# A change to a kernel

A Trainium2 kernel in Tile for eight cores. Each change is traced through the code before it is run; then its result is given, and at the end why.

## The inputs

From the reference program:

~~~python
kernel_name = 'mk_cond_seq_d2_seqx_r4_4bc551'
~~~

The reference program's inputs, by name, type and shape, before any split over the cores:

~~~text
x: bfloat16 [2, 1024, 288]
cond_1152: bfloat16 [2, 288]
L0_cond_W_qkv: bfloat16 [288, 864]
L0_cond_b_qkv: bfloat16 [864]
L0_cond_W_proj: bfloat16 [288, 288]
L0_cond_b_proj: bfloat16 [288]
L0_cond_W_fc1: bfloat16 [288, 1152]
L0_cond_b_fc1: bfloat16 [1152]
L0_cond_W_fc2: bfloat16 [1152, 288]
L0_cond_b_fc2: bfloat16 [288]
L0_cond_W_ada: bfloat16 [288, 1728]
L0_cond_b_ada: bfloat16 [1728]
L1_cond_qkv_w: bfloat16 [288, 864]
L1_cond_qkv_b: bfloat16 [864]
L1_cond_proj_w: bfloat16 [288, 288]
L1_cond_proj_b: bfloat16 [288]
L1_cond_fc1_w: bfloat16 [288, 1152]
L1_cond_fc1_b: bfloat16 [1152]
L1_cond_fc2_w: bfloat16 [1152, 288]
L1_cond_fc2_b: bfloat16 [288]
L1_cond_ada_w: bfloat16 [288, 1728]
L1_cond_ada_b: bfloat16 [1728]
~~~

## The kernel

This version passes the check below.

~~~python
from contextlib import ExitStack
import concourse.bass as bass
from concourse import mybir
BF = mybir.dt.bfloat16
F32 = mybir.dt.float32
HF = mybir.dt.float16
I32 = mybir.dt.int32
ACT = mybir.ActivationFunctionType
ALU = mybir.AluOpType
AX = mybir.AxisListType
ENGINES = {mybir.EngineType.PE, mybir.EngineType.Activation, mybir.EngineType.DVE}
P = 128
C, H, D, FF = 288, 16, 18, 1152
BIG = 32768.0
DIAG = (0, 1)
SCALE = D ** -0.5
SHIFT = 45.0
SHIFT1 = 128.0
RSQRT_MAGIC = 1594948968.0
RC2 = 0.375 ** 0.4
NAMES = [
    dict(qkv=("L0_cond_W_qkv", "L0_cond_b_qkv"), proj=("L0_cond_W_proj", "L0_cond_b_proj"),
         fc1=("L0_cond_W_fc1", "L0_cond_b_fc1"), fc2=("L0_cond_W_fc2", "L0_cond_b_fc2"),
         ada=("L0_cond_W_ada", "L0_cond_b_ada")),
    dict(qkv=("L1_cond_qkv_w", "L1_cond_qkv_b"), proj=("L1_cond_proj_w", "L1_cond_proj_b"),
         fc1=("L1_cond_fc1_w", "L1_cond_fc1_b"), fc2=("L1_cond_fc2_w", "L1_cond_fc2_b"),
         ada=("L1_cond_ada_w", "L1_cond_ada_b")),
]
def input_shard_spec():
    return {"x": ("core_a", None, None), "cond_1152": ("core_a", None)}
def kk(k):
    return 97 if k == 2 else 96
def interleave(*streams):
    done = [None] * len(streams)
    live = list(enumerate(streams))
    while live:
        for i, g in list(live):
            try:
                next(g)
            except StopIteration as e:
                done[i] = e.value
                live.remove((i, g))
    return done
def kernel(tc, ins, outs):
    nc = tc.nc
    x_d, out_d = ins["x"], outs[0]
    pid = nc.partition_id()
    c4 = pid % 4
    b2 = pid // 4
    rg = [list(range(8))]
    with ExitStack() as es:
        cp = es.enter_context(tc.sbuf_pool(name="const", bufs=1))
        wk = es.enter_context(tc.sbuf_pool(name="work", bufs=2))
        pp = es.enter_context(tc.sbuf_pool(name="pexp", bufs=4))
        psS = es.enter_context(tc.psum_pool(name="psS", bufs=2))
        psO = es.enter_context(tc.psum_pool(name="psO", bufs=2))
        psM = es.enter_context(tc.psum_pool(name="psM", bufs=2))
        dr = es.enter_context(tc.tile_pool(name="dram", bufs=1, space=bass.MemoryType.DRAM))
        def ct(shape, dt, name):
            return cp.tile(shape, dt, name=name)
        def mtile(shape, dt=F32):
            return psM.tile(shape, dt, name="m", tag="m")
        scr = ct([1, 1], F32, "scr")
        nc.vector.memset(scr[:], 0.0)
        cT = ct([97, 3], BF, "cT")
        nc.sync.dma_start(out=cT[0:96, :], in_=ins["cond_1152"][0, :].rearrange("(k p) -> p k", p=96),
                          allow_slow_non_contiguous=True)
        xb = ct([P, 8, C], BF, "xb")
        for n in range(2):
            src = x_d[0, bass.ds(c4 * 256 + n * 128, 128), :].rearrange("(G t) d -> t G d", G=8)
            nc.sync.dma_start(out=xb[:, n, :], in_=src)
        wada_m = [None, None]
        wada_r = [None, None]
        wqkv = [None, None]
        wfc1 = [None, None]
        wfc2 = [None, None]
        bfc2 = [None, None]
        def wload(name, bias, lo, hi, tag, eng):
            t = ct([97, 3, hi - lo], BF, tag)
            eng.dma_start(out=t[0:96, :, :], in_=ins[name][:, lo:hi].rearrange("(k p) n -> p k n", p=96))
            eng.dma_start(out=t[96:97, 2, :], in_=ins[bias][lo:hi].unsqueeze(0))
            return t
        wada_m[0] = wload(*NAMES[0]["ada"], 0, 2 * C, "wadam0", nc.scalar)
        nc.scalar.activation(out=scr[:], in_=scr[:], func=ACT.Exp)
        for q in range(1, 4):
            off = ((c4 + q) % 4) * 256
            nc.sync.dma_start(out=xb[:, 2 * q:2 * q + 2, :],
                              in_=x_d[0, bass.ds(off, 256), :].rearrange("(p n) d -> p n d", n=2))
            if q == 1:
                wqkv[0] = wload(*NAMES[0]["qkv"], 0, 3 * C, "wqkv0", nc.sync)
        wada_r[0] = wload(*NAMES[0]["ada"], 2 * C, 6 * C, "wadar0", nc.sync)
        wproj0 = wload(*NAMES[0]["proj"], 0, C, "wproj0", nc.sync)
        def load_fc(l):
            wfc1[l] = wload(*NAMES[l]["fc1"], 0, FF, f"wfc1{l}", nc.sync)
            wfc2[l] = ct([P, 9, C], BF, f"wfc2{l}")
            nc.sync.dma_start(out=wfc2[l][:], in_=ins[NAMES[l]["fc2"][0]][:, :].rearrange("(f p) n -> p f n", p=P))
            bfc2[l] = ct([1, C], BF, f"bfc2{l}")
            nc.sync.dma_start(out=bfc2[l][:], in_=ins[NAMES[l]["fc2"][1]][:].unsqueeze(0))
        load_fc(0)
        wada_m[1] = wload(*NAMES[1]["ada"], 0, 2 * C, "wadam1", nc.sync)
        wqkv[1] = wload(*NAMES[1]["qkv"], 0, 3 * C, "wqkv1", nc.sync)
        wada_r[1] = wload(*NAMES[1]["ada"], 2 * C, 6 * C, "wadar1", nc.sync)
        wp1 = ct([P, 4, C], BF, "wp1")
        nc.vector.memset(wp1[:], 0.0)
        pw = ins["L1_cond_proj_w"][:, :].rearrange("(j a d) n -> j d a n", a=4, j=4)
        for j in range(4):
            nc.sync.dma_start(out=wp1[32 * j:32 * j + D, :, :], in_=pw[j])
        nc.sync.dma_start(out=wp1[D:D + 1, 0, :], in_=ins["L1_cond_proj_b"][:].unsqueeze(0))
        load_fc(1)
        ones = ct([P, P], HF, "ones")
        ident = ct([P, P], HF, "ident")
        identb = ct([P, P], BF, "identb")
        warm = ct([P, 512], HF, "warm")
        nc.vector.memset(warm[:], 0.0)
        nc.gpsimd.memset(ident[:], 0.0)
        nc.gpsimd.affine_select(out=ident[:], in_=ident[:], compare_op=ALU.not_equal, fill=1.0,
                                base=0, pattern=[[-1, P]], channel_multiplier=1)
        wq0 = ct([97, 3, 1024], BF, "wq0")
        nc.gpsimd.memset(wq0[:].rearrange("p k (h d) -> p k h d", d=32)[:, :, :, D:32], 0.0)
        row = wq0[96:97, 2, 0:1024].rearrange("p (s h d) -> p s h d", s=2, d=32)
        nc.gpsimd.memset(row[:, 1], 0.0)
        nc.gpsimd.memset(row[:, 0, :, D:D + 1], -SHIFT / SCALE)
        nc.gpsimd.memset(row[:, 1, :, D:D + 1], 1.0)
        xT = ct([97, 3, 1024], HF, "xT")
        nc.gpsimd.memset(xT[96:97, 2, :], 1.0)
        Qt = ct([P, 4, 256], HF, "Qt")
        QZ = ct([P, len(DIAG), 2, 4, P], HF, "QZ")
        mask4 = ct([P, 4], HF, "mask4")
        mf = ct([P, 4], F32, "mf")
        nc.vector.tensor_reduce(out=mf[:], in_=ident[:].rearrange("p (b r) -> p b r", r=32), axis=AX.X, op=ALU.add)
        nc.vector.tensor_copy(out=mask4[:], in_=mf[:])
        Vb = ct([P, 8, H, D + 1], HF, "Vb")
        nc.gpsimd.memset(Vb[:, :, :, D:D + 1], 1.0)
        Vg = Vb[:].rearrange("p t (g h) d -> p t g h d", h=4)
        nc.gpsimd.memset(ones[:], 1.0)
        nc.gpsimd.tensor_copy(out=identb[:], in_=ident[:])
        sil = ct([97, 3], HF, "sil")
        sf = ct([96, 3], F32, "sf")
        nc.vector.memset(sil[:], 1.0)
        def mods(w, sec, name):
            ps = mtile([96, 2, 3])
            for i in range(2):
                for f in range(3):
                    for k in range(3):
                        o = (sec + i) * C + f * 96
                        nc.tensor.matmul(ps[:, i, f:f + 1], lhsT=w[0:kk(k), k, o:o + 96], rhs=sil[0:kk(k), k:k + 1],
                                         start=(k == 0), stop=(k == 2))
            m = ct([96, 2, 3], F32, name)
            nc.vector.tensor_copy(out=m[:, 0], in_=ps[:, 0])
            nc.vector.tensor_scalar(out=m[:, 1], in0=ps[:, 1], scalar1=1.0, scalar2=None, op0=ALU.add)
            return m
        def modulate(out, ps, m, engs):
            for k in range(3):
                if engs[k] is nc.scalar:
                    nc.scalar.activation(out=out[:, k], in_=ps[:, k], func=ACT.Identity, scale=m[:, 1, k:k + 1],
                                         bias=m[:, 0, k:k + 1])
                else:
                    nc.vector.tensor_scalar(out=out[:, k], in0=ps[:, k], scalar1=m[:, 1, k:k + 1],
                                            scalar2=m[:, 0, k:k + 1], op0=ALU.mult, op1=ALU.add)
        def ln_steps(srcs, dsts, engs):
            n = len(srcs)
            mv = wk.tile([P, n, 2], F32, name="mv", tag=f"mv{n}")
            sts = [wk.tile([P, 6], F32, name="st", bufs=4) for _ in range(n)]
            for i in range(n):
                nc.vector.bn_stats(out=sts[i][:], in_=srcs[i])
                yield
            for i in range(n):
                nc.vector.bn_aggr(out=mv[:, i, :], in_=sts[i][:])
                yield
            ve, y, t, rs, nb = [wk.tile([P, n], F32, name=f"ln{k}", tag=f"ln{k}_{n}") for k in range(5)]
            nc.vector.tensor_scalar(out=ve[:], in0=mv[:, :, 1], scalar1=1e-6, scalar2=None, op0=ALU.add)
            yield
            nc.vector.tensor_scalar(out=y[:].bitcast(I32), in0=ve[:].bitcast(I32), scalar1=-0.5, scalar2=RSQRT_MAGIC,
                                    op0=ALU.mult, op1=ALU.add)
            yield
            nc.vector.tensor_tensor(out=t[:], in0=y[:], in1=y[:], op=ALU.mult)
            yield
            nc.vector.tensor_tensor(out=t[:], in0=t[:], in1=ve[:], op=ALU.mult)
            yield
            nc.vector.scalar_tensor_tensor(out=t[:], in0=t[:], scalar=RC2 * 10 / 3, in1=t[:], op0=ALU.subtract,
                                           op1=ALU.mult)
            yield
            nc.vector.scalar_tensor_tensor(out=rs[:], in0=t[:], scalar=5 * RC2 * RC2, in1=y[:], op0=ALU.add,
                                           op1=ALU.mult)
            yield
            if any(e is not nc.vector for e in engs):
                nc.vector.scalar_tensor_tensor(out=nb[:], in0=mv[:, :, 0], scalar=-1.0, in1=rs[:], op0=ALU.mult,
                                               op1=ALU.mult)
                yield
            for i in range(n):
                if engs[i] is nc.vector:
                    nc.vector.tensor_scalar(out=dsts[i], in0=srcs[i], scalar1=mv[:, i, 0:1], scalar2=rs[:, i:i + 1],
                                            op0=ALU.subtract, op1=ALU.mult)
                elif engs[i] is nc.scalar:
                    nc.scalar.activation(out=dsts[i], in_=srcs[i], func=ACT.Identity, scale=rs[:, i:i + 1],
                                         bias=nb[:, i:i + 1])
                else:
                    nc.gpsimd.tensor_scalar(out=dsts[i], in0=srcs[i], scalar1=rs[:, i:i + 1], scalar2=nb[:, i:i + 1],
                                            op0=ALU.mult, op1=ALU.add)
        def ln(srcs, dsts, engs):
            for _ in ln_steps(srcs, dsts, engs):
                pass
        side = []
        def side_step():
            if side and next(side[0], True):
                side.pop(0)
        def ln_other(q, xh):
            return ln_steps([xb[:, 2 * q + i, :] for i in range(2)], [xh[:, i, :] for i in range(2)], [nc.gpsimd] * 2)
        xhp = [wk.tile([P, 2, C], HF, name="xhr", tag=f"xhr{q}", bufs=1) for q in range(4)]
        def ln_cols(q, xh, m, eng):
            ps = mtile([96, 3, 256], HF)
            for k in range(3):
                for i in range(2):
                    nc.tensor.transpose(ps[:, k, i * 128:(i + 1) * 128], xh[:, i, k * 96:(k + 1) * 96], ident[:])
            modulate(xT[0:96, :, q * 256:(q + 1) * 256], ps, m, [eng] * 3)
        def wcols(s):
            return wq0[:, :, s * 512:(s + 1) * 512].rearrange("p k (h d) -> p k h d", d=32)[:, :, :, 0:D]
        KT = ct([P, 4, 1024], HF, "KT")
        def q_group(g):
            ps = mtile([P, 256])
            for k in range(3):
                nc.tensor.matmul(ps[:], lhsT=wq0[0:kk(k), k, 128 * g:128 * g + 128], rhs=xT[0:kk(k), k, 0:256],
                                 start=(k == 0), stop=(k == 2))
            nc.vector.tensor_copy(out=Qt[:, g, :], in_=ps[:])
            if g in DIAG:
                for n in range(2):
                    nc.gpsimd.tensor_tensor(out=QZ[:, g, n], in1=mask4[:].unsqueeze(2).to_broadcast([P, 4, P]),
                                            in0=Qt[:, g, n * P:(n + 1) * P].unsqueeze(1).to_broadcast([P, 4, P]), op=ALU.mult)
        def k_group(g, lo, n, copy=nc.vector.tensor_copy):
            ps = mtile([P, n])
            for k in range(3):
                nc.tensor.matmul(ps[:], lhsT=wq0[0:kk(k), k, 512 + 128 * g:512 + 128 * g + 128],
                                 rhs=xT[0:kk(k), k, lo:lo + n], start=(k == 0), stop=(k == 2))
            copy(out=KT[:, g, lo:lo + n], in_=ps[:])
        def v_tile(t):
            ps = mtile([P, C])
            for k in range(3):
                nc.tensor.matmul(ps[:], lhsT=xT[0:kk(k), k, t * 128:(t + 1) * 128], rhs=wqkv[0][0:kk(k), k, 2 * C:],
                                 start=(k == 0), stop=(k == 2))
            nc.vector.tensor_copy(out=Vb[:, t, :, 0:D], in_=ps[:].rearrange("p (h d) -> p h d", d=D))
        good = ct([P, 2, H], HF, "good")
        STEPS = [(g, half, kp) for kp in range(4) for g in range(4) for half in range(2)]
        O0 = []
        Sq, ptq = {}, {}
        def diag(s):
            return STEPS[s][0] in DIAG and STEPS[s][2] > 0
        def scores(s):
            g, half, kp = STEPS[s]
            Sq[s] = psS.tile([P, 2, 512], F32, name="S")
            for kt in range(2):
                keys = slice((kp * 2 + kt) * 128, (kp * 2 + kt + 1) * 128)
                if diag(s):
                    nc.tensor.matmul(Sq[s][:, kt, :], lhsT=KT[:, g, keys], rhs=QZ[:, g, half].rearrange("p i q -> p (i q)"),
                                     start=True, stop=True)
                    continue
                for j in range(2):
                    r = slice(64 * half + 32 * j, 64 * half + 32 * j + 32)
                    nc.tensor.matmul(Sq[s][:, j, kt * 256:(kt + 1) * 256], lhsT=KT[r, g, keys], rhs=Qt[r, g, :],
                                     start=True, stop=True)
        def expo(s):
            ptq[s] = pp.tile([P, 1024], BF, name="pt")
            nc.scalar.activation(out=ptq[s][:], in_=Sq[s][:].rearrange("p b q -> p (b q)"), func=ACT.Exp, scale=SCALE)
        def pv(s):
            g, half, kp = STEPS[s]
            for i in range(8):
                if diag(s):
                    kt, h, n = i // 4, i % 4, half
                else:
                    h, kt, n = 2 * half + i // 4, i // 2 % 2, i % 2
                t = kp * 2 + kt
                nc.tensor.matmul(O0[n][:, 4 * g + h, :], lhsT=ptq[s][:, i * P:(i + 1) * P], rhs=Vb[:, t, 4 * g + h, :],
                                 start=(g == 0 and t == 0 and h == 0), stop=(t == 7), skip_group_check=True)
        def in_range(out, rc, shape):
            cl = wk.tile(shape, F32, name="cl")
            nc.vector.tensor_scalar(out=cl[:], in0=rc, scalar1=1e-30, scalar2=1e25, op0=ALU.max, op1=ALU.min)
            nc.vector.tensor_tensor(out=out, in0=cl[:], in1=rc, op=ALU.is_equal)
        def bad_rows(g, name):
            ps = mtile([1, 2 * H])
            nc.tensor.matmul(ps[:], lhsT=ones[:, 0:1], rhs=g, start=True, stop=True)
            cnt = ct([1, 1], F32, "cnt" + name)
            nc.vector.tensor_reduce(out=cnt[:], in_=ps[:], axis=AX.X, op=ALU.add)
            flag = ct([1, 1], I32, "flag" + name)
            nc.vector.tensor_scalar(out=flag[:], in0=cnt[:], scalar1=-1.0, scalar2=2.0 * P * H, op0=ALU.mult, op1=ALU.add)
            return flag
        def normalise(O):
            rc = wk.tile([P, H], F32, name="rc")
            nc.vector.reciprocal(out=rc[:], in_=O[:, :, D])
            ob = wk.tile([P, C], HF, name="ob")
            nc.vector.tensor_tensor(out=ob[:].rearrange("p (h d) -> p h d", d=D), in0=O[:, :, 0:D],
                                    in1=rc[:].unsqueeze(2).to_broadcast([P, H, D]), op=ALU.mult)
            return rc, ob
        obm = ct([P, 2, 4, 4 * D], HF, "obm")
        nmax = ct([P, 4, 32], HF, "nmax")
        def attention_with_max():
            nc.vector.memset(nmax[:], 0.0)
            for n in range(2):
                with tc.For_i(0, 4) as g:
                    K, Q, V = [wk.tile(shape, HF, name=nm) for nm, shape in
                               (("Kg", [P, 1024]), ("Qg", [P, P]), ("Vg", [P, 8, 4, D + 1]))]
                    nc.scalar.copy(out=K[:], in_=KT[:, bass.ds(g, 1), :].squeeze(1))
                    nc.vector.tensor_copy(out=Q[:], in_=Qt[:, bass.ds(g, 1), n * P:(n + 1) * P].squeeze(1))
                    nc.gpsimd.tensor_copy(out=V[:], in_=Vg[:, :, bass.ds(g, 1)].squeeze(2))
                    for i in range(4):
                        S = psS.tile([P, 2, 512], F32, name="S")
                        for t in range(2):
                            nc.tensor.matmul(S[:, t, :], lhsT=Q[32 * i:32 * i + 32],
                                             rhs=K[32 * i:32 * i + 32, t * 512:(t + 1) * 512], start=True, stop=True)
                        nc.vector.tensor_reduce(out=nmax[:, i, D:D + 1], in_=S[:], axis=AX.XY, op=ALU.max, negate=True)
                    ps = mtile([P, P], HF)
                    nc.tensor.transpose(ps[:], nmax[:].rearrange("p i d -> p (i d)"), ident[:])
                    nc.vector.tensor_tensor(out=Q[:], in0=Q[:], in1=ps[:], op=ALU.add)
                    O = psO.tile([P, 4, 19], F32, name="O")
                    for half in range(2):
                        for t0 in (0, 4):
                            S = psS.tile([P, 2, 4, P], F32, name="S")
                            for j in range(2):
                                r = slice(64 * half + 32 * j, 64 * half + 32 * j + 32)
                                for t in range(4):
                                    nc.tensor.matmul(S[:, j, t, :], lhsT=K[r, (t0 + t) * 128:(t0 + t + 1) * 128], rhs=Q[r],
                                                     start=True, stop=True)
                            pt = pp.tile([P, 2, 4, P], BF, name="pt")
                            nc.scalar.activation(out=pt[:], in_=S[:], func=ACT.Exp, scale=SCALE)
                            for j in range(2):
                                h = 2 * half + j
                                for t in range(4):
                                    nc.tensor.matmul(O[:, h, :], lhsT=pt[:, j, t, :], rhs=V[:, t0 + t, h, :],
                                                     start=(h == 0 and t0 + t == 0), stop=(t0 + t == 7),
                                                     skip_group_check=True)
                    rec = wk.tile([P, 4], F32, name="rc4")
                    nc.vector.reciprocal(out=rec[:], in_=O[:, :, D])
                    nc.vector.tensor_tensor(out=obm[:, n, bass.ds(g, 1), :].squeeze(1).rearrange("p (h d) -> p h d", d=D),
                                            in0=O[:, :, 0:D], in1=rec[:].unsqueeze(2).to_broadcast([P, 4, D]), op=ALU.mult)
            return [obm[:, n].rearrange("p g c -> p (g c)") for n in range(2)]
        W = {}
        silr = ct([97, 3, P], HF, "silr")
        oT = ct([97, 3, 256], HF, "oT")
        hT = [ct([97, 3, 256], HF, f"hT{i}") for i in range(3)]
        for t in [oT] + hT:
            nc.gpsimd.memset(t[96:97, 2, :], 1.0)
        xas = [ct([P, C], F32, f"xa{n}") for n in range(2)]
        xhs = [ct([P, C], HF, f"xh{n}") for n in range(2)]
        x1 = [ct([P, C], F32, f"x1_{n}") for n in range(2)]
        x1b = [ct([P, C], BF, f"x1b{n}") for n in range(2)]
        x1all = [dr.tile([8, P, C], BF, name=f"x1all{n}") for n in range(2)]
        def heat(n):
            ps = psS.tile([P, 2, 512], F32, name="S")
            for _ in range(n):
                nc.tensor.matmul(ps[:, 0, :], lhsT=KT[:, 0, 0:128], rhs=KT[:, 0, 0:512], start=True, stop=True)
        def transposed(srcs, dst, m=None):
            pa = mtile([96, 2, 256], HF)
            pb = mtile([96, 256], HF)
            for k in range(3):
                for i in range(2):
                    o = (pb[:, i * 128:(i + 1) * 128] if k == 2 else pa[:, k, i * 128:(i + 1) * 128])
                    nc.tensor.transpose(o, srcs[i][:, k * 96:(k + 1) * 96], ident[:])
            if m is None:
                nc.vector.tensor_copy(out=dst[0:96, 0:2], in_=pa[:])
                nc.scalar.copy(out=dst[0:96, 2], in_=pb[:])
            else:
                for k in range(3):
                    nc.vector.tensor_scalar(out=dst[0:96, k], in0=(pb[:] if k == 2 else pa[:, k]), scalar1=m[:, 1, k:k + 1],
                                            scalar2=m[:, 0, k:k + 1], op0=ALU.mult, op1=ALU.add)
        def ln2(srcs):
            ln([t[:] for t in srcs], [t[:] for t in xhs], engs=[nc.vector, nc.scalar])
        def mlp(l, outs, after_fc1=()):
            h = hT[2 * l]
            gelu = ACT.Gelu if l else ACT.Gelu_apprx_tanh
            nc.scalar.activation(out=scr[:], in_=xas[1][0:1, 0:1], func=gelu)
            heat(8)
            ln2(xas)
            transposed(xhs, h, W[f"mlp{l}"])
            heat(2)
            gT = wk.tile([P, 9, 256], HF, name="gT", bufs=1)
            wf1, wf2, bf2 = wfc1[l], W[f"fc2_{l}"], W[f"bfc2_{l}"]
            for f0 in range(0, 9, 2):
                nf = min(2, 9 - f0)
                if f0 % 4 == 0:
                    ps = psS.tile([P, 2, 2, 256], F32, name="S")
                for f in range(nf):
                    for k in range(3):
                        o = (f0 + f) * 128
                        nc.tensor.matmul(ps[:, (f0 // 2) % 2, f, :], lhsT=wf1[0:kk(k), k, o:o + 128], rhs=h[0:kk(k), k, :],
                                         start=(k == 0), stop=(k == 2))
                nc.scalar.activation(out=gT[:, f0:f0 + nf, :], in_=ps[:, (f0 // 2) % 2, 0:nf, :],
                                     func=gelu)
            for f in after_fc1:
                f()
            for n in range(2):
                po = mtile([P, C])
                nc.tensor.matmul(po[:], lhsT=ones[0:1, :], rhs=bf2[0:1, :], start=True, stop=False)
                for f in range(9):
                    nc.tensor.matmul(po[:], lhsT=gT[:, f, n * 128:(n + 1) * 128], rhs=wf2[:, f, :], start=False,
                                     stop=(f == 8))
                nc.vector.tensor_tensor(out=outs[n][:], in0=po[:], in1=xas[n][:], op=ALU.add)
        def gate_row(l, sec, name):
            w = wada_r[l]
            ps = mtile([P, C])
            for k in range(3):
                nc.tensor.matmul(ps[:], lhsT=silr[0:kk(k), k, :], rhs=w[0:kk(k), k, (sec - 2) * C:(sec - 1) * C],
                                 start=(k == 0), stop=(k == 2))
            g = ct([P, C], HF, name)
            nc.vector.tensor_copy(out=g[:], in_=ps[:])
            return g
        def gated(w, g, f, e):
            nc.vector.tensor_tensor(out=w[:].bitcast(HF)[:, f:e], in0=w[:, f:e],
                                    in1=g[:].unsqueeze(1).to_broadcast([P, e - f, C]), op=ALU.mult)
        def prep_proj0():
            g = gate_row(0, 2, "g0")
            wf = ct([97, 3, C], HF, "wproj0f")
            nc.vector.tensor_tensor(out=wf[0:96], in0=wproj0[0:96], in1=g[0:96].unsqueeze(1).to_broadcast([96, 3, C]),
                                    op=ALU.mult)
            nc.vector.tensor_tensor(out=wf[96:97, 2], in0=wproj0[96:97, 2], in1=g[96:97], op=ALU.mult)
            W["proj0"] = wf
        class Rest:
            def __init__(self, w):
                self.w = w
            def __getitem__(self, key):
                p, k, c = key
                return self.w[p, k, slice(c.start - 2 * C, c.stop - 2 * C)]
        def prep_mlp(l):
            W[f"mlp{l}"] = mods(Rest(wada_r[l]), 3, f"mlp{l}")
        def prep_msa1():
            W["msa1"] = mods(wada_m[1], 0, "msa1")
        def prep_fc2(l, part):
            if part == 0:
                W[f"g{l}"] = gate_row(l, 5, f"gm{l}")
                W[f"fc2_{l}"] = wfc2[l][:].bitcast(HF)
                b = ct([1, C], HF, f"bf2{l}")
                nc.vector.tensor_tensor(out=b[:], in0=bfc2[l][:], in1=W[f"g{l}"][0:1, :], op=ALU.mult)
                W[f"bfc2_{l}"] = b
            gated(wfc2[l], W[f"g{l}"], 3 * part, 3 * part + 3)
        def prep_proj1(part):
            if part == 0:
                W["g1"] = gate_row(1, 2, "g1")
                W["proj1"] = wp1[:].bitcast(HF)
            gated(wp1, W["g1"], 2 * part, 2 * part + 2)
        qkvp, onp, nms = [], [], []
        sel = ct([P, 4, P], BF, "sel")
        def prep_pads():
            oneh = ct([P, 8], F32, "oneh")
            nc.vector.tensor_reduce(out=oneh[:], in_=ident[:].rearrange("p (b r) -> p r b", r=8), axis=AX.X, op=ALU.add)
            one32 = ct([P, 4], F32, "one32")
            nc.vector.tensor_reduce(out=one32[:], in_=ident[:].rearrange("p (b r) -> p r b", r=32)[:, 0:4], axis=AX.X,
                                    op=ALU.add)
            nc.gpsimd.tensor_copy(out=sel[:], in_=one32[:].unsqueeze(2).to_broadcast([P, 4, P]))
            for n in range(2):
                t = ct([P, 4, 32], BF, f"nm{n}")
                nc.gpsimd.memset(t[:], 0.0)
                nms.append(t)
                t = ct([P, 3, H, 32], HF, f"qkvp{n}")
                nc.gpsimd.memset(t[:, 0], 0.0)
                nc.gpsimd.memset(t[:, 1], 0.0)
                nc.gpsimd.memset(t[:, 2], 0.0)
                nc.gpsimd.tensor_copy(out=t[:, 0, :, D:D + 8], in_=oneh[:].unsqueeze(1).to_broadcast([P, H, 8]))
                nc.gpsimd.tensor_scalar(out=t[:, 1, :, D:D + 8], in0=oneh[:].unsqueeze(1).to_broadcast([P, H, 8]),
                                        scalar1=BIG, scalar2=0.0, op0=ALU.mult, op1=ALU.add)
                nc.gpsimd.memset(t[:, 0, :, D + 8:D + 9], 1.0)
                nc.gpsimd.memset(t[:, 1, :, D + 8:D + 9], -BIG - SHIFT1)
                nc.gpsimd.memset(t[:, 2, :, D:D + 1], 1.0)
                qkvp.append(t)
                t = ct([P, 4, 4, 32], HF, f"onp{n}")
                nc.gpsimd.memset(t[:], 0.0)
                nc.gpsimd.memset(t[:, :, :, D:D + 1], 1.0)
                onp.append(t)
        def exchange(dsts, srcs, pattern="R p f -> S R p f"):
            with tc.collective(replica_groups=rg, shared_outs=[d[:] for d in dsts], sems=1) as cc:
                (recv,) = cc.sems
                inc = sum(cc.remote_dma_broadcast_einops(d[:], s[:], remote_sem=recv, repeat=pattern)
                          for d, s in zip(dsts, srcs))
                cc.wait_inc(recv, inc, acquire=[d[:] for d in dsts])
        xres = [ct([P, C], BF, f"xres{m}") for m in range(2)]
        res = [ct([P, C], BF, f"res{m}") for m in range(2)]
        gs = [ct([P, 8, C], BF, f"gs{n}") for n in range(2)]
        ov = out_d[:, :, :].rearrange("b (h c n g) d -> n b c h g d", h=16, c=4, n=2)
        def load_xres(n):
            src = x1all[n][bass.ds(b2 * 4, 4), :, :].rearrange("q (m g e c) d -> m e c q g d", m=2, g=8, e=2)
            for m in range(2):
                for e in range(2):
                    for q in range(4):
                        r0 = 32 * q + 16 * n + 8 * e
                        nc.sync.dma_start(out=xres[m][r0:r0 + 8, :], in_=src[m, e, bass.ds(c4, 1), q].squeeze(0))
        o1 = [ct([P, 4, P], HF, f"o1_{n}") for n in range(2)]
        tq = [ct([P, 3, 4, P], HF, f"tq{n}") for n in range(2)]
        vs = [ct([P, 4, P], HF, f"vs{n}") for n in range(2)]
        good1 = ct([P, 2, H], HF, "good1")
        def l1_qkv(n, s):
            h = hT[1]
            ps = mtile([P, C])
            for k in range(3):
                nc.tensor.matmul(ps[:], lhsT=h[0:kk(k), k, n * 128:(n + 1) * 128],
                                 rhs=wqkv[1][0:kk(k), k, s * C:(s + 1) * C], start=(k == 0), stop=(k == 2))
            nc.scalar.copy(out=qkvp[n][:, s, :, 0:D], in_=ps[:].rearrange("p (h d) -> p h d", d=D))
            nc.vector.transpose(out=tq[n][:, s].rearrange("p g (h e) -> p h g e", h=H),
                                in_=qkvp[n][:, s].rearrange("p h (g e) -> p h g e", e=8))
        def l1_vs(n):
            ps = mtile([P, 4, P], HF)
            for ug in range(4):
                nc.tensor.transpose(ps[:, ug, :], tq[n][:, 2, ug, :], ident[:])
            nc.scalar.copy(out=vs[n][:], in_=ps[:])
        def row_max(n):
            nm = nms[n]
            for jj in range(2):
                ps = psS.tile([P, 2, 4, P], F32, name="S")
                for j in range(2):
                    r = 32 * (2 * jj + j)
                    for ug in range(4):
                        nc.tensor.matmul(ps[:, j, ug, :], lhsT=tq[n][r:r + 27, 0, ug, :], rhs=tq[n][r:r + 27, 1, ug, :],
                                         start=True, stop=True)
                nc.vector.tensor_reduce(out=nm[:, 2 * jj:2 * jj + 2, 0:4], in_=ps[:], axis=AX.X, op=ALU.max, negate=True)
            ps = mtile([P, P], BF)
            nc.tensor.transpose(ps[:], nm[:].rearrange("p j u -> p (j u)"), identb[:])
            mT = wk.tile([P, P], BF, name="mT")
            nc.vector.tensor_copy(out=mT[:], in_=ps[:])
            return mT
        def l1_exp(n, mT=None):
            pts = []
            for jj in range(2):
                ps = psS.tile([P, 2, 4, P], F32, name="S")
                for j in range(2):
                    r = 32 * (2 * jj + j)
                    for ug in range(4):
                        nc.tensor.matmul(ps[:, j, ug, :], lhsT=tq[n][r:r + 27, 1, ug, :], rhs=tq[n][r:r + 27, 0, ug, :],
                                         start=True, stop=(mT is None))
                        if mT is not None:
                            nc.tensor.matmul(ps[:, j, ug, :], lhsT=sel[r:r + 4, ug, :], rhs=mT[r:r + 4, :],
                                             start=False, stop=True)
                pt = wk.tile([P, 2, 4, P], BF, name="pt1", bufs=4)
                nc.scalar.activation(out=pt[:], in_=ps[:], func=ACT.Exp, scale=SCALE)
                pts.append(pt)
            return pts
        def l1_out(n, pts, checked):
            O = psO.tile([P, 4, 4, 19], F32, name="O")
            for jj in range(2):
                for j in range(2):
                    r = 32 * (2 * jj + j)
                    for ug in range(4):
                        nc.tensor.matmul(O[:, ug, 2 * jj + j, :], lhsT=pts[jj][:, j, ug, :], rhs=vs[n][:, ug, r:r + 19],
                                         start=True, stop=True)
            rec = wk.tile([P, 4, 4], F32, name="rec")
            nc.vector.reciprocal(out=rec[:], in_=O[:, :, :, D])
            on = onp[n]
            nc.vector.tensor_tensor(out=on[:, :, :, 0:D], in0=O[:, :, :, 0:D],
                                    in1=rec[:].unsqueeze(3).to_broadcast([P, 4, 4, D]), op=ALU.mult)
            if checked:
                in_range(good1[:, n, :], rec[:].rearrange("p a b -> p (a b)"), [P, H])
        def l1_cols(n):
            on = onp[n]
            ps = mtile([P, 4, P], HF)
            for ug in range(4):
                nc.tensor.transpose(ps[:, ug, :], on[:, ug].rearrange("p j r -> p (j r)"), ident[:])
            e = nc.vector.tensor_copy if n == 0 else nc.scalar.copy
            e(out=o1[n][:], in_=ps[:])
        def l0_front(obs, flagged=None):
            transposed(obs, oT)
            for n in range(2):
                ps = mtile([P, C])
                for k in range(3):
                    nc.tensor.matmul(ps[:], lhsT=oT[0:kk(k), k, n * 128:(n + 1) * 128], rhs=W["proj0"][0:kk(k), k, :],
                                     start=(k == 0), stop=(k == 2))
                if n == 0 and flagged is not None:
                    flagged()
                nc.vector.tensor_tensor(out=xas[n][:], in0=ps[:], in1=xb[:, n, :], op=ALU.add)
        def l1_front():
            for n in range(2):
                ps = mtile([P, C])
                for a in range(4):
                    nc.tensor.matmul(ps[:], lhsT=o1[n][:, a, :], rhs=W["proj1"][:, a, :], start=(a == 0), stop=(a == 3))
                nc.vector.tensor_tensor(out=xas[n][:], in0=ps[:], in1=xres[n][:], op=ALU.add)
        fill = {s: [] for s in range(32)}
        def at(s, f, *args):
            fill[s].append(lambda: f(*args))
        def sides(n):
            for _ in range(n):
                side_step()
        at(0, q_group, 1)
        at(0, k_group, 1, 0, 256)
        at(0, sides, 3)
        at(1, v_tile, 0)
        at(1, v_tile, 1)
        at(1, sides, 3)
        at(2, q_group, 2)
        at(2, k_group, 2, 0, 256)
        at(2, sides, 3)
        at(3, sides, 9)
        at(3, q_group, 3)
        at(3, k_group, 3, 0, 256)
        for b in range(1, 4):
            def cols(b):
                while len(side) > 3 - b:
                    side_step()
                ln_cols(b, xhp[b], msa0, nc.vector)
            o = 8 * b
            if b > 1:
                for i in range(6):
                    at(o - 12 + i, sides, 2)
            at(o - 4 if b == 1 else o - 5, cols, b)
            for i, g in zip((-3, -1, 1, 3), range(4)):
                at(o + i, k_group, g, b * 256, 256)
            for i in range(2):
                at(o - 2 + i, v_tile, 2 * b + i)
        at(9, prep_pads)
        at(10, prep_proj0)
        at(14, prep_fc2, 0, 0)
        at(17, prep_fc2, 0, 1)
        at(21, prep_fc2, 0, 2)
        at(26, prep_mlp, 0)
        at(28, prep_proj1, 0)
        at(29, prep_proj1, 1)
        def warmup(n):
            for _ in range(n):
                ps = mtile([P, 512])
                nc.tensor.matmul(ps[:], lhsT=warm[:, 0:128], rhs=warm[:], start=True, stop=True)
        with tc.manual_schedule(engines=ENGINES):
            warmup(9)
            nc.scalar.activation(out=sf[:], in_=cT[0:96, :], func=ACT.Exp, scale=-1.0)
            nc.vector.tensor_scalar(out=sf[:], in0=sf[:], scalar1=1.0, scalar2=None, op0=ALU.add)
            nc.vector.reciprocal(out=sf[:], in_=sf[:])
            nc.vector.tensor_tensor(out=sil[0:96, :], in0=cT[0:96, :], in1=sf[:], op=ALU.mult)
            ln([xb[:, i, :] for i in range(2)], [xhp[0][:, i, :] for i in range(2)], [nc.vector, nc.scalar])
            nc.gpsimd.tensor_copy(out=silr[:], in_=sil[:].unsqueeze(2).to_broadcast([97, 3, P]))
            msa0 = mods(wada_m[0], 0, "msa0")
            side.extend(ln_other(q, xhp[q]) for q in range(1, 4))
            side_step()
            warmup(6)
            ln_cols(0, xhp[0], msa0, nc.vector)
            warmup(3)
            side_step()
            for k in range(3):
                w = wqkv[0][:, k, :].rearrange("p (s h d) -> p s h d", s=3, d=D)
                nc.scalar.copy(out=wcols(0)[0:kk(k), k], in_=w[0:kk(k), 0])
            for k in range(3):
                w = wqkv[0][:, k, :].rearrange("p (s h d) -> p s h d", s=3, d=D)
                nc.vector.tensor_copy(out=wcols(1)[0:96, k], in_=w[0:96, 1])
            q_group(0)
            k_group(0, 0, 256, nc.scalar.copy)
            warmup(2)
            scores(0)
            scores(1)
            O0.extend(psO.tile([P, H, 19], F32, name="O") for _ in range(2))
            for s in range(32):
                expo(s)
                if s > 1:
                    pv(s - 2)
                for f in fill[s]:
                    f()
                if s + 2 < 32:
                    scores(s + 2)
            pv(30)
            pv(31)
        pe = mybir.EngineType.PE
        with tc.manual_schedule(engines={pe}):
            heat(4)
            obs = []
            for n in range(2):
                rc, ob = normalise(O0[n])
                in_range(good[:, n, :], rc[:], [P, H])
                obs.append(ob)
            flags = []
            l0_front(obs, lambda: flags.append(bad_rows(good[:].rearrange("p n h -> p (n h)"), "0")))
        bad = nc.values_load(flags[0][:], min_val=0, max_val=2 * P * H)
        with tc.If(bad > 0, preferred_fallthrough_block=True):
            l0_front(attention_with_max())
        with tc.manual_schedule(engines={pe}):
            mlp(0, x1, [lambda i=i: prep_fc2(1, i) for i in range(3)])
            prep_msa1()
            heat(5)
            for n in range(2):
                nc.scalar.copy(out=x1b[n][:], in_=x1[n][:])
            nc.scalar.activation(out=scr[:], in_=x1b[1][0:1, 0:1], func=ACT.Exp)
            ln2(x1)
            transposed(xhs, hT[1], W["msa1"])
            heat(2)
            for n in range(2):
                l1_qkv(n, 1)
                l1_qkv(n, 0)
            l1_qkv(0, 2)
            prep_mlp(1)
            exchange(x1all, x1b)
            for n in range(2):
                load_xres(n)
            pts = [l1_exp(0)]
            l1_vs(0)
            l1_qkv(1, 2)
            pts.append(l1_exp(1))
            l1_out(0, pts[0], True)
            l1_vs(1)
            l1_cols(0)
            l1_out(1, pts[1], True)
            heat(2)
            l1_cols(1)
            flag = bad_rows(good1[:].rearrange("p n h -> p (n h)"), "1")
            l1_front()
        bad = nc.values_load(flag[:], min_val=0, max_val=2 * P * H)
        with tc.If(bad > 0, preferred_fallthrough_block=True):
            for n in range(2):
                l1_out(n, l1_exp(n, row_max(n)), False)
                l1_cols(n)
            l1_front()
        with tc.manual_schedule(engines={pe}):
            mlp(1, res)
        for n in range(2):
            exchange(gs[n:n + 1], res[n:n + 1], "R p f -> S p R f")
            for b in range(2):
                for c in range(4):
                    e = nc.sync if c % 2 == 0 else nc.scalar
                    e.dma_start(out=ov[n, b, c], in_=gs[n][:, 4 * b + c, :])
~~~

## The check

Each version is built for the chip and then run in the instruction-level simulator with its race detector on. The run must end, and the outputs must be finite and agree with the reference within bounds. A version can fail by a data race, a semaphore race, a deadlock, NaN or inf, wrong values, a read of memory that it has not written, or a refusal by the build. The simulator fills memory that was never written with NaN and refuses most reads of bytes that still belong to an earlier tile. Tile gives a tile its slot at its first write; tiles of one tag take their slots in the order in which the code first writes them, while other ready work may be reordered; a deadlock over slots is found when the kernel is built. The race detector takes semaphore waits and drains, with what follows from them, as order. Queue order serves between TensorE's matmuls and transposes, except in the row-tile case below; on another engine it does not order a compute instruction's write after an earlier compute instruction's read, whatever the distance. It also counts as data races, when nothing orders them, two engines on one PSUM bank and 32-partition quadrant, reads included; two matmuls from different row tiles of one tiling mode into one bank and quadrant; and two Pool instructions in which different Q7 cores both read or both write the same 16 partitions, the cores being counted from each operand's start partition. A wait on an engine's compute instruction covers its earlier compute instructions. Most reads of SBUF or PSUM bytes last written under another tensor's name are refused, padding included.

## Change 1, to the kernel above

~~~diff
--- before.py
+++ after.py
@@ -51,7 +51,7 @@
     with ExitStack() as es:
         cp = es.enter_context(tc.sbuf_pool(name="const", bufs=1))
         wk = es.enter_context(tc.sbuf_pool(name="work", bufs=2))
-        pp = es.enter_context(tc.sbuf_pool(name="pexp", bufs=4))
+        pp = es.enter_context(tc.sbuf_pool(name="pexp", bufs=8))
         psS = es.enter_context(tc.psum_pool(name="psS", bufs=2))
         psO = es.enter_context(tc.psum_pool(name="psO", bufs=2))
         psM = es.enter_context(tc.psum_pool(name="psM", bufs=2))
@@ -115,13 +115,14 @@
         nc.gpsimd.memset(ident[:], 0.0)
         nc.gpsimd.affine_select(out=ident[:], in_=ident[:], compare_op=ALU.not_equal, fill=1.0,
                                 base=0, pattern=[[-1, P]], channel_multiplier=1)
-        wq0 = ct([97, 3, 1024], BF, "wq0")
-        nc.gpsimd.memset(wq0[:].rearrange("p k (h d) -> p k h d", d=32)[:, :, :, D:32], 0.0)
+        wq0 = ct([P, 3, 1024], BF, "wq0")
+        nc.vector.memset(wq0[96:128], 0.0)
+        nc.gpsimd.memset(wq0[0:96].rearrange("p k (h d) -> p k h d", d=32)[:, :, :, D:32], 0.0)
         row = wq0[96:97, 2, 0:1024].rearrange("p (s h d) -> p s h d", s=2, d=32)
-        nc.gpsimd.memset(row[:, 1], 0.0)
         nc.gpsimd.memset(row[:, 0, :, D:D + 1], -SHIFT / SCALE)
         nc.gpsimd.memset(row[:, 1, :, D:D + 1], 1.0)
-        xT = ct([97, 3, 1024], HF, "xT")
+        xT = ct([P, 3, 1024], HF, "xT")
+        nc.gpsimd.memset(xT[96:128], 0.0)
         nc.gpsimd.memset(xT[96:97, 2, :], 1.0)
         Qt = ct([P, 4, 256], HF, "Qt")
         QZ = ct([P, len(DIAG), 2, 4, P], HF, "QZ")
@@ -219,7 +220,7 @@
         def q_group(g):
             ps = mtile([P, 256])
             for k in range(3):
-                nc.tensor.matmul(ps[:], lhsT=wq0[0:kk(k), k, 128 * g:128 * g + 128], rhs=xT[0:kk(k), k, 0:256],
+                nc.tensor.matmul(ps[:], lhsT=wq0[:, k, 128 * g:128 * g + 128], rhs=xT[:, k, 0:256],
                                  start=(k == 0), stop=(k == 2))
             nc.vector.tensor_copy(out=Qt[:, g, :], in_=ps[:])
             if g in DIAG:
@@ -229,8 +230,8 @@
         def k_group(g, lo, n, copy=nc.vector.tensor_copy):
             ps = mtile([P, n])
             for k in range(3):
-                nc.tensor.matmul(ps[:], lhsT=wq0[0:kk(k), k, 512 + 128 * g:512 + 128 * g + 128],
-                                 rhs=xT[0:kk(k), k, lo:lo + n], start=(k == 0), stop=(k == 2))
+                nc.tensor.matmul(ps[:], lhsT=wq0[:, k, 512 + 128 * g:512 + 128 * g + 128],
+                                 rhs=xT[:, k, lo:lo + n], start=(k == 0), stop=(k == 2))
             copy(out=KT[:, g, lo:lo + n], in_=ps[:])
         def v_tile(t):
             ps = mtile([P, C])
@@ -264,11 +265,12 @@
             g, half, kp = STEPS[s]
             for i in range(8):
                 if diag(s):
-                    kt, h, n = i // 4, i % 4, half
+                    kt, h, n, c = i // 4, i % 4, half, i
                 else:
-                    h, kt, n = 2 * half + i // 4, i // 2 % 2, i % 2
+                    n, j, kt = i // 4, i // 2 % 2, i % 2
+                    h, c = 2 * half + j, 4 * j + 2 * kt + n
                 t = kp * 2 + kt
-                nc.tensor.matmul(O0[n][:, 4 * g + h, :], lhsT=ptq[s][:, i * P:(i + 1) * P], rhs=Vb[:, t, 4 * g + h, :],
+                nc.tensor.matmul(O0[n][:, 4 * g + h, :], lhsT=ptq[s][:, c * P:(c + 1) * P], rhs=Vb[:, t, 4 * g + h, :],
                                  start=(g == 0 and t == 0 and h == 0), stop=(t == 7), skip_group_check=True)
         def in_range(out, rc, shape):
             cl = wk.tile(shape, F32, name="cl")
@@ -293,12 +295,12 @@
         nmax = ct([P, 4, 32], HF, "nmax")
         def attention_with_max():
             nc.vector.memset(nmax[:], 0.0)
-            for n in range(2):
+            with tc.For_i(0, 2) as n:
                 with tc.For_i(0, 4) as g:
                     K, Q, V = [wk.tile(shape, HF, name=nm) for nm, shape in
                                (("Kg", [P, 1024]), ("Qg", [P, P]), ("Vg", [P, 8, 4, D + 1]))]
                     nc.scalar.copy(out=K[:], in_=KT[:, bass.ds(g, 1), :].squeeze(1))
-                    nc.vector.tensor_copy(out=Q[:], in_=Qt[:, bass.ds(g, 1), n * P:(n + 1) * P].squeeze(1))
+                    nc.vector.tensor_copy(out=Q[:], in_=Qt[:, bass.ds(g, 1), bass.ds(n * P, P)].squeeze(1))
                     nc.gpsimd.tensor_copy(out=V[:], in_=Vg[:, :, bass.ds(g, 1)].squeeze(2))
                     for i in range(4):
                         S = psS.tile([P, 2, 512], F32, name="S")
@@ -328,7 +330,7 @@
                                                      skip_group_check=True)
                     rec = wk.tile([P, 4], F32, name="rc4")
                     nc.vector.reciprocal(out=rec[:], in_=O[:, :, D])
-                    nc.vector.tensor_tensor(out=obm[:, n, bass.ds(g, 1), :].squeeze(1).rearrange("p (h d) -> p h d", d=D),
+                    nc.vector.tensor_tensor(out=obm[:, bass.ds(n, 1), bass.ds(g, 1), :].squeeze(1).squeeze(1).rearrange("p (h d) -> p h d", d=D),
                                             in0=O[:, :, 0:D], in1=rec[:].unsqueeze(2).to_broadcast([P, 4, D]), op=ALU.mult)
             return [obm[:, n].rearrange("p g c -> p (g c)") for n in range(2)]
         W = {}
@@ -366,7 +368,7 @@
             h = hT[2 * l]
             gelu = ACT.Gelu if l else ACT.Gelu_apprx_tanh
             nc.scalar.activation(out=scr[:], in_=xas[1][0:1, 0:1], func=gelu)
-            heat(8)
+            heat(6 if l == 0 else 8)
             ln2(xas)
             transposed(xhs, h, W[f"mlp{l}"])
             heat(2)
@@ -572,40 +574,37 @@
         def sides(n):
             for _ in range(n):
                 side_step()
+        def cols(b):
+            while len(side) > 3 - b:
+                side_step()
+            ln_cols(b, xhp[b], msa0, nc.vector)
         at(0, q_group, 1)
         at(0, k_group, 1, 0, 256)
         at(0, sides, 3)
-        at(1, v_tile, 0)
-        at(1, v_tile, 1)
-        at(1, sides, 3)
-        at(2, q_group, 2)
-        at(2, k_group, 2, 0, 256)
-        at(2, sides, 3)
-        at(3, sides, 9)
+        at(1, q_group, 2)
+        at(1, k_group, 2, 0, 256)
+        at(1, sides, 4)
+        at(2, v_tile, 0)
+        at(2, sides, 9)
         at(3, q_group, 3)
         at(3, k_group, 3, 0, 256)
+        at(4, v_tile, 1)
+        at(4, cols, 1)
         for b in range(1, 4):
-            def cols(b):
-                while len(side) > 3 - b:
-                    side_step()
-                ln_cols(b, xhp[b], msa0, nc.vector)
             o = 8 * b
             if b > 1:
-                for i in range(6):
+                for i in range(7):
                     at(o - 12 + i, sides, 2)
-            at(o - 4 if b == 1 else o - 5, cols, b)
-            for i, g in zip((-3, -1, 1, 3), range(4)):
+                at(o - 5, cols, b)
+            for i, g in zip((-3, -1, 1, 2), range(4)):
                 at(o + i, k_group, g, b * 256, 256)
-            for i in range(2):
-                at(o - 2 + i, v_tile, 2 * b + i)
+            at(o, v_tile, 2 * b)
+            at(o + (3 if b == 3 else 4), v_tile, 2 * b + 1)
         at(9, prep_pads)
-        at(10, prep_proj0)
-        at(14, prep_fc2, 0, 0)
+        at(11, prep_proj0)
+        at(15, prep_fc2, 0, 0)
         at(17, prep_fc2, 0, 1)
-        at(21, prep_fc2, 0, 2)
-        at(26, prep_mlp, 0)
-        at(28, prep_proj1, 0)
-        at(29, prep_proj1, 1)
+        at(23, prep_fc2, 0, 2)
         def warmup(n):
             for _ in range(n):
                 ps = mtile([P, 512])
@@ -621,9 +620,9 @@
             msa0 = mods(wada_m[0], 0, "msa0")
             side.extend(ln_other(q, xhp[q]) for q in range(1, 4))
             side_step()
-            warmup(6)
+            warmup(2)
             ln_cols(0, xhp[0], msa0, nc.vector)
-            warmup(3)
+            warmup(2)
             side_step()
             for k in range(3):
                 w = wqkv[0][:, k, :].rearrange("p (s h d) -> p s h d", s=3, d=D)
@@ -637,16 +636,19 @@
             scores(0)
             scores(1)
             O0.extend(psO.tile([P, H, 19], F32, name="O") for _ in range(2))
+            done = 0
             for s in range(32):
                 expo(s)
-                if s > 1:
-                    pv(s - 2)
+                while done <= s - (5 if s < 26 else 2 + (31 - s) // 2):
+                    pv(done)
+                    done += 1
                 for f in fill[s]:
                     f()
                 if s + 2 < 32:
                     scores(s + 2)
-            pv(30)
-            pv(31)
+            while done < 32:
+                pv(done)
+                done += 1
         pe = mybir.EngineType.PE
         with tc.manual_schedule(engines={pe}):
             heat(4)
@@ -661,7 +663,8 @@
         with tc.If(bad > 0, preferred_fallthrough_block=True):
             l0_front(attention_with_max())
         with tc.manual_schedule(engines={pe}):
-            mlp(0, x1, [lambda i=i: prep_fc2(1, i) for i in range(3)])
+            prep_mlp(0)
+            mlp(0, x1, [lambda i=i: prep_fc2(1, i) for i in range(3)] + [lambda i=i: prep_proj1(i) for i in range(2)])
             prep_msa1()
             heat(5)
             for n in range(2):
~~~

### Trace

1. The hunks, in order.
 - `pexp` goes from 4 to 8 bufs of tag `pt` (2048 bytes per partition each).
 - `wq0` and `xT` become 128 partitions. Rows 96:128 are zeroed by VectorE for `wq0` and by Pool for `xT`; the Pool pad memset shrinks to rows 0:96 and `row[:, 1]` loses its memset.
 - `q_group` and `k_group` contract over all 128 partitions.
 - `pv` gets a new index order for the non-diagonal steps.
 - `attention_with_max` gets a dynamic outer loop; `Qt` and `obm` take register offsets.
 - `heat(8)` becomes 6 for layer 0.
 - The `fill` table is re-timed, and `prep_mlp(0)` and `prep_proj1` leave it.
 - Warmup counts shrink.
 - The `pv` lag becomes 5, shrinking at the end.
 - `prep_mlp(0)` is called before `mlp(0, ...)`, and `prep_proj1` joins the `after_fc1` list.

2. Space. Constants: input and weights 65,152 bytes; `ones` to `warm` 1,792; `wq0`, `xT` 12,288; `Qt`, `QZ` 6,144; `Vb` 4,864; `KT` 8,192; `obm`, `nmax` 1,408; `silr`, `oT`, `hT` 6,912; `xas`, `xhs`, `x1`, `x1b` 6,912; gates and folded weights 5,184; `sel`, `nm`, `qkvp`, `onp` 9,728; `xres`, `res`, `gs` 11,520; `o1`, `tq`, `vs` 10,240; small tiles about 600. That is near 150,900. The work pool adds `xhr` 4,608 and about 22,460 more (`pt1` 8,192, `gT` 4,608, `Kg` 4,096, `Vg` 2,432 among it). `pexp` adds 16,384. The total is about 194,400 bytes. The Trainium skill's SBUF page gives about 208 KiB usable, 212,992 bytes. It fits with over 18,000 to spare; widening `wq0` and `xT` in partitions costs nothing, since those bytes were reserved on all partitions.

3. Who writes each byte that the 128-row matmuls read? In `wq0`, rows 0:96 have columns D:32 of all 32 head slots from the Pool memset, and columns 0:D from `wcols(0)` (ScalarE) and `wcols(1)` (VectorE). Rows 96:128 are all zeroed by `nc.vector.memset(wq0[96:128], 0.0)`. Row 96, k=2 then gets `-SHIFT / SCALE`, 1.0 and the q bias. In `xT`, rows 0:96 come from `modulate`, and rows 96:128 from the new memset followed by 1.0 at row 96, k=2. Everything is written under its own name.

4. Values. Rows 97:127 give 0·0. Row 96 for k=0,1 gives 0·0. Row 96 for k=2 gives the same bias term as with 97 rows. In the K half, row 96 was zeroed by `row[:, 1]`; now the 32-row memset does that, and the 1.0 at D follows it in program order. The sums are unchanged.

5. Could the memsets race? `row` on Pool follows a VectorE write of the same bytes: two engines, a dependency Tile tracks. On Pool, `xT[96:128]` counts core 0 on 96-111, and `xT[96:97]` also starts at 96 with core 0, so the same core writes there. For `wq0`, Pool's first memset ends at row 95 and the row writes are at 96, so no partition group is shared. A start at 96 with 32 partitions is an ordinary quadrant. The two `xT` writes also share bytes, again a dependency Tile tracks; for these pairs the suspicion closes.

6. `pv` indices. `scores` puts head j, key tile kt, queries n at `Sq[:, j, kt*256 + n*128]`, so the block is 4j+2kt+n. The new `c = 4 * j + 2 * kt + n` matches. Diagonal steps use c=i as before.
 Start flags: step 0 is (g0, half 0, kp 0). At i=0 n=0,j=0,kt=0 starts bank O0[0]; at i=4 n=1,j=0,kt=0 starts O0[1]. Each is the first matmul in its bank. Head 1 later finds clear bits and overwrites, as the PSUM page describes. No second start occurs, because t=0, h=0, g=0 arises only in step 0.

7. Lag and slots. s=5 emits pv(0); s=25 emits pv(20). At s=26 the bound is 22, at 27 it is 23, at 28 it is 25, at 29 it is 26, at 30 it is 28, at 31 it is 29; 30 and 31 follow. `expo(s)` needs slot s-8 free; by iteration s-1 pv(s-6) has been emitted, so its reader precedes it. For s=8, pv(0) was emitted at 5. At the tail the lag only shrinks. No slot cycle forms.

8. V readiness. pv(0) at s=5 reads t=0,1, written in fills 2 and 4. pv(8) at 13 reads t=2,3 from fills 8 and 12. pv(16) at 21 reads t=4,5 from fills 16 and 20. pv(24) is emitted at 28, and `v_tile(7)` is in fill 24+3=27. This is the tightest case, and the special `3 if b == 3` closes it.

9. K and Q readiness. `scores(s+2)` follows `fill[s]`. scores(2) at 0 uses g=1 from fill 0; scores(4) at 2 uses fill 1; scores(6) at 4 uses fill 3. For block b, groups are written at o-3, o-1, o+1, o+2 and needed at o-2, o, o+2, o+4. Columns come at 4, 11 and 19, ahead of the k groups at 5, 13 and 21, and ahead of the v tiles at 8, 16 and 24. Within fill 4, `cols` needs xhp[1].

10. Side streams. Each generator yields 11 times and ends on the 12th call. Two calls before the loop plus 3, 4 and 9 give 18, so q=1 is complete and q=2 is at 6. `cols` also drains by `while len(side) > 3 - b`. At most seven pairs follow per block, and an empty list is guarded. `cols` takes `b` as an argument and finds `msa0` at call time, after its assignment.

11. PSUM. Apart from the `warmup` tiles, which nothing reads, `mtile` users remain write-then-read in program order. The row-tiled `scores` keep row tile j in bank j; a reused S slot has been read by `expo` on ScalarE, whose wait covers the earlier tile. K=128 matmuls in the `m` banks are one row tile.

12. Moved preparation. `prep_mlp(0)` sets `W["mlp0"]` before `mlp` reads it. `prep_proj1(0)` sets `W["g1"]` and `W["proj1"]`, part 1 uses `W["g1"]`, and `l1_front` reads later. `after_fc1` runs before `po`, so psM order stays first written, first read. The in-place `gated` is element for element under the same tensor.

13. The dynamic n. Inside the loops n occurs only in `Qt` and `obm`. `bass.ds(n * P, P)` is a register expression of the kind already used in `bass.ds(c4 * 256 + n * 128, 128)`. `obm[:, ds(n,1), ds(g,1), :]` is [P,1,1,72], and two squeezes give [P,72], then [P,4,18]; dim 0 is still the partitions. Starts are multiples of 2 bytes. The list after the loop uses its own Python n. Whether two nested loops build inside an `If` rests on the builder and is the least certain point; no printed line speaks against it.

14. Weighing. No access lacks its writer, and no slot or index is off. The riskiest new access is the 128-row read of `wq0` and `xT`, closed by the two memsets of 96:128; next is `v_tile(7)` in fill 27 ahead of pv(24) at 28. A remaining doubt is the nested dynamic loop at build time. The forecast is a pass.

Verdict before the run: it passes the check (chance of passing: 86 in 100).

### Result

The version passed the check.

## Why change 1 passed

A near version read memory that it had not written, or went out of bounds:

~~~text
concourse.bass_interp.WorkerFailure: Worker process crashed during simulation: 1 (exit code 1), 2 (exit code 1), 3 (exit code 1), 4 (exit code 1), 5 (exit code 1), 6 (exit code 1), 7 (exit code 1), 8 (exit code 1)
Worker 1 raised RuntimeError: Attempt to read data for sbuf tensor Vb_197 (id: 33) accessed memory that's partially uninitialized
(The other workers' errors are in this exception's `raised`, and on stderr.)
~~~

From that version to this one:

~~~diff
--- before.py
+++ after.py
@@ -600,5 +600,5 @@
                 at(o + i, k_group, g, b * 256, 256)
             at(o, v_tile, 2 * b)
-            at(o + 4, v_tile, 2 * b + 1)
+            at(o + (3 if b == 3 else 4), v_tile, 2 * b + 1)
         at(9, prep_pads)
         at(11, prep_proj0)
~~~

The place most likely to break is `V` readiness under the new `pv` lag. In iteration s the loop runs `expo(s)`, then the `while done <= s - (...)` calls to `pv`, then `fill[s]`. At s=27 the bound is 23; at s=28 it is 28 - (2 + 3 // 2) = 25, so pv(24) and pv(25) are emitted before `fill[28]`. Both have kp=3 and read `Vb` tiles t=6 and 7. `at(o + (3 if b == 3 else 4), v_tile, 2 * b + 1)` puts `v_tile(7)` in fill 27, one iteration earlier.

The near version had `at(o + 4, ...)`, so with o=24 `v_tile(7)` came in fill 28, after those reads in the code. There only the `D:D + 1` column of tile 7 had been set, by the Pool memset, which fits "partially uninitialized" for `Vb_197`. The message names no instruction; pv(24) at kt=1 is the likely reader.

Blocks 1 and 2 keep `o + 4`: fills 12 and 20 precede pv(8) at 13 and pv(16) at 21, where the lag is still 5. The rule comes from the check and the message: a matmul's read traced before the only write of its bytes has no writer to wait for, and the simulator refuses it.

On a chip. No chip run of this version is shown, and a pass in the simulator leaves that open.

The trace in hindsight. The forecast was right. Step 8 decided it: it set fill 27 against pv(24) at 28 and singled out the `3 if b == 3` term, the very line the near version lacked.

One false phrase, in step 8: "This is the tightest case". All four odd tiles have the same margin of one iteration: fills 4, 12, 20 and 27 against pv(0) at 5, pv(8) at 13, pv(16) at 21 and pv(24) at 28.

Step 13 rested on a guess about the builder; the result settles that the nested `For_i` inside the `If` builds. Whether that arm was executed is not shown. The byte total, the yield count of 11 and the lag bounds recount correctly.

To carry over. When a software-pipelined loop shortens its lag near the end, recompute for each late consumer the iteration in which it is emitted, and check that its producer's fill slot comes strictly earlier when fills run after consumers.
